# A change to a kernel

A Trainium2 kernel in raw Bass. Each change is traced through the code before it is run; then its result is given, and at the end why.

## The kernel

This version passes the check below. Parts that the changes do not touch are left out, as marked.

~~~python
import math
from contextlib import ExitStack
import concourse.bass as bass
from concourse import mybir
F32 = mybir.dt.float32
BF16 = mybir.dt.bfloat16
FP16 = mybir.dt.float16
I32 = mybir.dt.int32
I16 = mybir.dt.int16
I8 = mybir.dt.int8
U16 = mybir.dt.uint16
U8 = mybir.dt.uint8
ALU = mybir.AluOpType
ACT = mybir.ActivationFunctionType
AX = mybir.AxisListType
ds = bass.ds
P = 128
BANK = 512
ROUND = 1.5 * 2.0 ** 23
EPS = 1e-5
TINY_SCALE = 1e-8
MX = 32
BIAS_ROWS = 96
MX_FLOOR = 2.0 ** -119
class Steps:
    def __init__(self, eng, sem, base=0):
        self.eng, self.sem, self.value = eng, sem, base
    def then_wait(self, ins):
        ins.then_inc(self.sem, 1)
        self.value = self.value + 1
        self.eng.wait_ge(self.sem, self.value)
class Phase:
# ... lines 33 to 39 left out
    def sb(self, name, shape, dt=F32):
        return self.stack.enter_context(self.nc.sbuf_tensor(f"{self.name}_{name}", shape, dt))
    def ps(self, name, shape, dt=F32):
        return self.stack.enter_context(self.nc.psum_tensor(f"{self.name}_{name}", shape, dt))
    def sem(self, name):
        return self.stack.enter_context(self.nc.semaphore(f"{self.name}_{name}"))
    def block(self):
        return self.stack.enter_context(self.nc.Block())
def over(ap, n):
    return ap.unsqueeze(2).to_broadcast([ap.shape[0], ap.shape[1], n])
def make_identities(nc, ident, identf):
    with Phase(nc, "ident") as ph:
# ... lines 52 to 54 left out
        def _(pool):
            for m in (ident, identf):
                nc.gpsimd.memset(m[:], 0.0).then_inc(cleared, 1)
            pool.wait_ge(cleared, 2)
            for m in (ident, identf):
# ... lines 60 to 62 left out
WORDS = 13
def prepare(nc, A, ident, identf, arena, scales, v_scale, q_dram, k_dram, v_dram, weights):
    K, T, C, F, H, HD = A.K, A.T, A.C, A.F, A.H, A.HD
    CC, FC = C // P, F // P
    KT, QT = -(-K // P), T // P
    FULL, REST = K // P, K % P
    PAIRS = FULL // 2
    assert KT == FULL + 1 and FULL % 2 == 0
    BYTE_TILES = 2 * WORDS
# ... lines 72 to 80 stand in the diff
        return t // 2 + t % 2 * WORDS if t < BYTE_TILES else t
# ... lines 82 to 88 stand in the diff
    mid, lo, b_parts = (late_places(BIAS_FIRST + (F + C) + i * (F + C) // 2, (F + C) // 2, BF16)[0:BIAS_ROWS]
                        for i in range(3))
    assert BIAS_FIRST + (F + C) * 5 // 2 <= W_FIRST
    w = [late_places(W_FIRST + i * PIECE, PIECE) for i in range(2)]
    wq8 = late_places(W_FIRST + 2 * PIECE, PIECE // 4, I8)
    wi = late_places(W_FIRST + 2 * PIECE + PIECE // 4, PIECE // 2, BF16)
    assert W_FIRST + 2 * PIECE + PIECE * 3 // 4 <= KT * C
    with Phase(nc, "p") as ph:
        wkv = ph.sb("wkv", [P, CC, 2 * C])
# ... lines 98 to 105 stand in the diff
        k8 = ph.sb("k8", [P, C], I8)
        kq = ph.sb("kq", [P, C])
        rest1 = ph.sb("rest1", [P, C])
        vabs = ph.sb("vabs", [P, C])
# ... lines 110 to 122 stand in the diff
        v8 = ctx_words[:, 0:HEAD // 2].bitcast(I8).rearrange("p (u t d) -> p u t d", u=2, d=HD)
# ... lines 124 to 136 stand in the diff
        steps_sem, set_up = ph.sem("vector_steps"), ph.sem("set_up")
        cT_ready, cT_copied = ph.sem("cT_ready"), ph.sem("cT_copied")
        k_ready, k_taken, v_ready, v_taken = (ph.sem(n) for n in ("k_ready", "k_taken", "v_ready", "v_taken"))
        kq_ready, hi_ready, rest_ready, mid_ready, lo_ready = (
            ph.sem(n) for n in ("kq_ready", "hi_ready", "rest_ready", "mid_ready", "lo_ready"))
        vabs_ready, vmax_done = ph.sem("vabs_ready"), ph.sem("vmax_done")
        kT_ready, kT_copied = ph.sem("kT_ready"), ph.sem("kT_copied")
# ... lines 144 to 152 stand in the diff
        v_stored = [ph.sem("even_v_stored"), ph.sem("odd_v_stored")]
        block = ph.block()
        def after_first(eng, sem, value):
            if value > 0:
                eng.wait_ge(sem, value)
        def rows(t):
            return REST if t == FULL else P
        def heads(ap):
            return ap.rearrange("p (h d) -> p h d", d=HD)
        def of_head(h):
            return v32[:, :, h * HD:(h + 1) * HD]
        def inverse_of(h, tiles):
            return inv_v[:, h * HD:(h + 1) * HD].unsqueeze(1).to_broadcast([P, tiles, HD])
        def piece_at(t, delay):
# ... lines 167 to 173 stand in the diff
                b = g % 3
                if g < PAIRS:
                    sp.dma_start(ctx[:, b], A.ctx[2 * g * P:2 * (g + 1) * P, :].rearrange(
                        "(i p) c -> p i c", p=P)).then_inc(c_loaded[b], 16)
                else:
                    sp.dma_start(ctx[0:REST, b, 0, :], A.ctx[FULL * P:K, :]).then_inc(c_loaded[b], 16)
            def load_piece(n):
                if n >= 2:
                    sp.wait_ge(w_bytes, n - 1)
                if n < PIECES // 2:
                    rows_of = A.w1[n * (PIECE // C) * P:(n + 1) * (PIECE // C) * P, :]
                    sp.dma_start(w[n % 2].rearrange("p (i c) -> p i c", c=C),
                                 rows_of.rearrange("(i p) c -> p i c", p=P)).then_inc(w_loaded[n % 2], 16)
                else:
                    i = n - PIECES // 2
                    sp.dma_start(w[n % 2], A.w2[i * P:(i + 1) * P, :]).then_inc(w_loaded[n % 2], 16)
            def store_piece(n):
                sp.wait_ge(w_copied, 2 * n + 2)
# ... lines 192 to 218 stand in the diff
                    store_keys(g - 1)
                if g >= 2 and g % 2 == 0 and g // 2 + 1 < PIECES:
# ... lines 221 to 238 stand in the diff
        def _(pool):
            def differences(t):
                r = rows(t)
                pool.wait_ge(hi_ready, t + 1)
                after_first(pool, mid_ready, t)
                after_first(pool, lo_ready, t)
                nc.gpsimd.tensor_tensor(rest1[0:r, :], kq[0:r, :], parts[0:r, 0, :], ALU.subtract).then_inc(rest_ready, 1)
                pool.wait_ge(mid_ready, t + 1)
                pool.wait_ge(rest_ready, t + 1)
                nc.gpsimd.tensor_tensor(parts[0:r, 2, :], rest1[0:r, :], parts[0:r, 1, :],
                                        ALU.subtract).then_inc(lo_ready, 1)
            for t in range(KT):
                differences(t)
            pool.wait_ge(vmax_done, KT + 1)
            nc.gpsimd.partition_all_reduce(v_scale[:], v_scale[:], P, bass.bass_isa.ReduceOp.max).then_inc(reduced, 1)
            pool.wait_ge(inv_ready, 1)
            for h in range(1, H, 2):
                for part in range(V_PARTS):
                    some = of_head(h)[:, part * KT // V_PARTS:(part + 1) * KT // V_PARTS, :]
# ... lines 258 to 285 stand in the diff
                last.then_inc(kT_ready, 1)
            def turn_weights(n, half):
                pe.wait_ge(wi_ready, n + 1)
                after_first(pe, w_copied, 2 * n + half)
                for i in range(8):
                    q = 8 * half + i
# ... lines 292 to 359 stand in the diff
                    place_of = stage[:, g % 2].rearrange("p n (k e) -> p n k e", e=2)[:, :, :, t % 2]
                else:
                    place_of = stage[:, g % 2, :, t % 2 * P:t % 2 * P + r]
                nc.scalar.activation(place_of[:, 0:8], ps_t[:, 0, :, 0:r], ACT.Copy)
                nc.scalar.activation(place_of[:, 8:12], ps_t[:, 1, 0:4, 0:r], ACT.Copy).then_inc(kT_copied, 1)
# ... lines 365 to 402 stand in the diff
                else:
                    act.wait_ge(v_scaled, V_PARTS * (h // 2 + 1))
                    after_first(act, v16_ready, h - 1)
                    nc.scalar.activation(v8[:, 1], of_head(h), ACT.Copy).then_inc(v_bytes, 1)
                    act.wait_ge(v_bytes, h // 2 + 1)
                after_first(act, v_stored[h % 2], 16 * (h // 2))
                nc.scalar.activation(v16[:, h % 2], v8[:, h % 2], ACT.Copy).then_inc(v16_ready, 1)
# ... lines 410 to 443 stand in the diff
                                                               ALU.mult, ALU.max))
                steps.then_wait(nc.vector.reciprocal(inv[0:r, :], kscale[0:r, :]))
                steps.then_wait(nc.vector.tensor_tensor(heads(k8[0:r, :]), heads(kf[0:r, :]),
                                                        over(inv[0:r, :], HD), ALU.mult))
                after_first(dve, rest_ready, t)
                nc.vector.tensor_tensor(heads(kq[0:r, :]), heads(k8[0:r, :]), over(kscale[0:r, :], HD),
                                        ALU.mult).then_inc(kq_ready, 1)
                dve.wait_ge(kq_ready, t + 1)
            def take_values(t):
                r = rows(t)
                if t == BIAS_TILE:
                    dve.wait_ge(b_stored, 16)
                if t == W_TILE:
                    dve.wait_ge(w_turned, 2 * PIECES)
                if t == FULL:
                    steps.then_wait(nc.vector.memset(v32[:, FULL, :], 0.0))
                dve.wait_ge(v_ready, t + 1)
                nc.vector.tensor_tensor(v32[0:r, place(t), :], ps_v[0:r, t % 2, :], bkv[0:r, C:2 * C],
                                        ALU.add).then_inc(v_taken, 1)
            def largest_value(t):
                r = rows(t)
                dve.wait_ge(vabs_ready, t + 1)
                dve.wait_ge(vmax_done, t + 1)
                nc.vector.tensor_tensor(v_scale[0:r, :], v_scale[0:r, :], vabs[0:r, :], ALU.max).then_inc(vmax_done, 1)
            blocks = lambda ap: ap.rearrange("p (b k) -> p b k", k=MX)
            def powers(n):
                dve.wait_ge(w_loaded[n % 2], n // 2 * 16 + 16)
                steps.then_wait(nc.vector.tensor_reduce(power[:], blocks(w[n % 2]), AX.X, ALU.max,
                                                        apply_absolute_value=True))
# ... lines 473 to 477 left out
            def weight_bytes(n):
                nc.vector.scalar_tensor_tensor(blocks(wq8), blocks(w[n % 2]), 32.0, over(inverse[:], MX),
                                               ALU.mult, ALU.mult).then_inc(w_bytes, 1)
            def weight_values(n):
                dve.wait_ge(w_bytes, n + 1)
                after_first(dve, w_turned, 2 * n)
                nc.vector.scalar_tensor_tensor(blocks(wi), blocks(wq8), 1.0 / 64.0, over(power[:], MX),
                                               ALU.mult, ALU.mult).then_inc(wi_ready, 1)
                dve.wait_ge(wi_ready, n + 1)
            def moments(t):
                if t % HALF_Q == 0:
                    dve.wait_ge(x_loaded[t // HALF_Q], 16)
                steps.then_wait(nc.vector.bn_stats(stats[:], x_tile(t)))
                steps.then_wait(nc.vector.bn_aggr(mv[:, t // HALF_Q, t % HALF_Q, :], stats[:]))
            def variances(i):
                nc.vector.tensor_scalar(var_eps[:, i, :], mv[:, i, :, 1], EPS, None, ALU.add).then_inc(var_ready, 1)
                dve.wait_ge(var_ready, i + 1)
            def deviations(i):
                a, r, v = rec[:, i, :], root[:, i, :], var_eps[:, i, :]
                dve.wait_ge(root_ready, i + 1)
                steps.then_wait(nc.vector.reciprocal(a, r))
                steps.then_wait(nc.vector.tensor_tensor(a, a, v, ALU.mult))
                steps.then_wait(nc.vector.tensor_tensor(a, a, r, ALU.add))
                steps.then_wait(nc.vector.tensor_scalar(a, a, 0.5, None, ALU.mult))
                steps.then_wait(nc.vector.reciprocal(rstd[:, i, :], a))
            def normalise(t):
                i, s = t // HALF_Q, t % HALF_Q
                nc.vector.tensor_scalar(x_tile(t), x_tile(t), mv[:, i, s, 0:1], rstd[:, i, s:s + 1],
                                        ALU.subtract, ALU.mult).then_inc(xn_ready, 1)
            nc.vector.memset(v_scale[:], 0.0).then_inc(vmax_done, 1)
            nc.vector.memset(floor[:], MX_FLOOR).then_inc(set_up, 1)
            nc.vector.memset(exponent[:], 0x7F800000).then_inc(set_up, 1)
            nc.vector.memset(b_parts, 0.0).then_inc(set_up, 1)
# ... lines 511 to 519 stand in the diff
                if piece_at(t, 1) is not None:
                    powers(piece_at(t, 1))
                if piece_at(t, 2) is not None:
# ... lines 523 to 577 stand in the diff
    ROWS = H * QT
    KT = -(-K // P)
    KP = KT * P
    FULL, REST = K // P, K % P
    PAIRS = ROWS // 2
# ... lines 583 to 590 left out
    V_PARTS = {1: (0, 13), 2: (13, 26), 3: (26, 39), 4: (39, KT)}
# ... lines 592 to 607 left out
    with Phase(nc, "a") as ph:
# ... lines 609 to 617 left out
        bias = ph.sb("bias", [P, 2])
# ... lines 619 to 633 left out
        def after_first(eng, sem, value):
            if not isinstance(value, int) or value > 0:
                eng.wait_ge(sem, value)
# ... lines 637 to 651 left out
        def _(pe):
            def scores(row, c, b, slot, q):
                after_first(pe, scores_taken, row * NCH + (c - 1))
                for n0 in range(0, size[c], BANK):
                    w = min(BANK, size[c] - n0)
                    last = nc.tensor.matmul(ps_s[:, b, n0:n0 + w], q,
# ... lines 658 to 660 left out
            def values(row, u, v_slot, part):
                lo, hi = V_PARTS[part]
# ... lines 663 to 667 left out
                for j in range(lo, hi):
                    last = nc.tensor.matmul(ps_o[:, u, 0:HD], nT[:, u, j, :], v_head[:, v_slot, j, :],
# ... lines 670 to 714 left out
        def _(act):
# ... lines 716 to 734 left out
            def exponent(row, u):
                act.wait_ge(bias_ready, row + 1)
                for half, out in enumerate((n8[:, u, :], n16[:, u, 0:K - HALF])):
                    after_first(act, turned[u][half], (row - u) * 8)
                    nc.scalar.activation(out, s_row[:, u, keys_of_half[half]], ACT.Exp, scale=row_scale[:, u, 0:1],
                                         bias=bias[:, u:u + 1],
# ... lines 741 to 800 left out
def finish(nc, A, identf, ident, arena, attn, zinv, v_scale, wp, vectors, wp_loaded, weights, out):
    T, C, F, H, HD = A.T, A.C, A.F, A.H, A.HD
    NT, CC, FC = T // P, C // P, F // P
# ... lines 804 to 816 left out
    parts = view((F + C) // 2, BF16)[0:BIAS_ROWS]
# ... lines 818 to 822 left out
    with Phase(nc, "f") as ph:
# ... lines 824 to 829 left out
        eps, half = ph.sb("eps", [P, 4]), ph.sb("half", [P, 4])
# ... lines 831 to 850 left out
        x_loaded = [ph.sem(f"x{i}_loaded") for i in range(4)]
        w1_loaded, w2_loaded, parts_loaded = ph.sem("w1_loaded"), ph.sem("w2_loaded"), ph.sem("parts_loaded")
        set_up, column_turned, column_ready, wp_scaled = (
            ph.sem(n) for n in ("set_up", "column_turned", "column_ready", "wp_scaled"))
# ... lines 855 to 865 left out
        def after_first(eng, sem, value):
            if value > 0:
                eng.wait_ge(sem, value)
# ... lines 869 to 925 left out
        def _(pe):
            def turn_heads(k):
# ... lines 928 to 931 left out
                for j in range(CC):
                    last = nc.tensor.transpose(ps_a[:, j, :], scaled[:, k % 2, j * P:(j + 1) * P], identf[:])
                last.then_inc(aT_ready, 1)
            def project(k):
                if k is None:
                    return
                pe.wait_ge(aT_copied, k + 1)
                after_first(pe, x1_ready, k)
                for j in range(CC):
                    last = nc.tensor.matmul(ps_p[:], aT[:, k % 2, j, :], wp[:, j, :],
                                            start=(j == 0), stop=(j == CC - 1))
                last.then_inc(p_ready, 1)
            def turn_hidden(k):
# ... lines 945 to 948 left out
                for j in range(CC):
                    last = nc.tensor.transpose(ps_h[:, j, :], hq[:, k % 2, j * P:(j + 1) * P], ident[:])
                last.then_inc(hT_ready, 1)
            def up(t):
# ... lines 953 to 955 left out
                for n in range(NB):
# ... lines 957 to 959 left out
                    for j in range(CC):
                        last = nc.tensor.matmul(ps_u[:, n % 2, :], hT[:, t % 2, j, :],
                                                w1[:, j, n * BANK:(n + 1) * BANK], start=False, stop=(j == CC - 1))
                    last.then_inc(up_ready, 1)
            def down(t):
# ... lines 965 to 967 left out
                for i in range(2):
                    after_first(pe, gT_copied, 2 * t + i - 1)
                    for j in range(8 * i, 8 * i + 8):
                        last = nc.tensor.transpose(ps_g[:, i, j - 8 * i, :], gq[:, t % 2, j * P:(j + 1) * P], ident[:])
# ... lines 972 to 974 left out
                for i in range(2):
                    pe.wait_ge(gT_copied, 2 * t + i + 1)
                    for j in range(8 * i, 8 * i + 8):
                        last = nc.tensor.matmul(ps_y[:], gT[:, t % 2, j, :], w2[:, j, :],
# ... lines 979 to 1057 left out
            def roots(i):
                act.wait_ge(var_ready, i + 1)
                nc.scalar.activation(root[:, i % 2, :], var_eps[:, i % 2, :], ACT.Sqrt).then_inc(root_ready, 1)
# ... lines 1061 to 1170 left out
def build(nc, A, out):
    T, K, C, F, H = A.T, A.K, A.C, A.F, A.H
    NT = T // P
    NK = -(-K // P)
    q_dram = nc.dram_tensor("q_transposed", (C, T), BF16, kind="Internal").ap()
# ... lines 1176 to 1180 left out
    with ExitStack() as stack:
        def sb(name, shape, dt=F32):
            return stack.enter_context(nc.sbuf_tensor(name, shape, dt))
        ident, identf = sb("ident", [P, P], BF16), sb("identf", [P, P])
        make_identities(nc, ident, identf)
        scales = sb("scales", [P, NT, H, 2])
        v_scale = sb("v_scale", [P, C])
        arena = sb("arena", [P, NK * C])
        prepare(nc, A, ident, identf, arena[:], scales, v_scale, q_dram, k_dram, v_dram, (w1_dram, w2_dram, bias_dram))
        with ExitStack() as attn_scope:
            attn = attn_scope.enter_context(nc.sbuf_tensor("attn", [P, NT, C], F32))
            zinv = attn_scope.enter_context(nc.sbuf_tensor("zinv", [P, H * NT], F32))
            wp = attn_scope.enter_context(nc.sbuf_tensor("wp", [P, C // P, C], F32))
# ... lines 1194 to 1203 left out
        self.ctx = t["ctx_2048"].rearrange("b t c -> (b t) c")
        self.wq, self.bq = t["L0_xattn_Wq"], t["L0_xattn_bq"]
        self.wkv, self.bkv = t["L0_xattn_Wkv"], t["L0_xattn_bkv"]
# ... lines 1207 to 1209 left out
        self.T, self.C = self.x.shape
        self.K = self.ctx.shape[0]
        self.F = self.w1.shape[0]
        self.H = 16
        self.HD = self.C // self.H
# ... lines 1215 to 1231 left out
~~~

## The check

Each version is built for the chip and then run in the instruction-level simulator with its race detector on. The run must end, and the outputs must be finite and agree with the reference within bounds. A version can fail by a data race, a semaphore race, a deadlock, NaN or inf, wrong values, a read of memory that it has not written, or a refusal by the build. The simulator fills memory that was never written with NaN and refuses most reads of bytes that still belong to an earlier tile.

## Change 1, to the kernel above

~~~diff
--- before.py
+++ after.py
@@ -72,9 +72,18 @@
     PIECE = 2048
     PIECES = 2 * F * C // P // PIECE
     B = PIECE // MX
-    X_TILE = 32
     V_PARTS = 3
     HALF_Q = QT // 2
+    FIRST_QUERY, SECOND_X = 22, 38
+    STATISTICS, PER_TILE = [10, 40], [1, 2]
+    ITEMS = []
+    for tile in range(KT):
+        ITEMS.append(("k", tile))
+        if FIRST_QUERY <= tile < FIRST_QUERY + QT and (tile - FIRST_QUERY) % 2 == 0:
+            ITEMS.append(("q", (tile - FIRST_QUERY) // 2))
+    ITEMS += [("q", t) for t in range(HALF_Q, QT)]
+    N = len(ITEMS)
+    item_of = {item: i for i, item in enumerate(ITEMS)}
     w1_dram, w2_dram, bias_dram = weights
     v32 = arena.rearrange("p (t c) -> p t c", c=C)
     def place(t):
@@ -82,7 +91,7 @@
     def late_places(first, words, dt=F32):
         v = arena[:, first:first + words]
         return v if dt == F32 else v.bitcast(dt)
-    BIAS_FIRST, BIAS_TILE = BYTE_TILES * C, BYTE_TILES
+    BIAS_FIRST, BIAS_TILE, BIAS_STEP = BYTE_TILES * C, BYTE_TILES, 4
     W_TILE = 39
     W_FIRST = W_TILE * C
     bias = late_places(BIAS_FIRST, F + C)[0:BIAS_ROWS]
@@ -98,8 +107,7 @@
         bkv = ph.sb("bkv", [P, 2 * C])
         wq = ph.sb("wq", [P, CC, C])
         bq = ph.sb("bq", [P, C])
-        x_first = ph.sb("x_first", [P, HALF_Q, C])
-        x_second = wkv[:].rearrange("p j n -> p (j n)").rearrange("p (t c) -> p t c", c=C)
+        x = ph.sb("x", [P, HALF_Q, C])
         ctx = ph.sb("ctx", [P, 3, 2, C])
         ctxT = ph.sb("ctxT", [P, 2, CC, P])
         kf = ph.sb("kf", [P, C])
@@ -110,13 +118,14 @@
         parts = ph.sb("parts", [P, 3, C], BF16)
         stage = ph.sb("stage", [P, 2, 3 * CC, 2 * P], BF16)
         amax, kscale, inv = (ph.sb(n, [P, H]) for n in ("amax", "kscale", "inv"))
-        wT = ph.sb("wT", [P, 2, PIECE], BF16)
+        wT = ph.sb("wT", [P, PIECE], BF16)
         power, inverse, floor = (ph.sb(n, [P, B]) for n in ("power", "inverse", "floor"))
         exponent = ph.sb("exponent", [P, B], I32)
         stats = ph.sb("stats", [P, 6])
         mv = ph.sb("mv", [P, 2, HALF_Q, 2])
         var_eps, root, rec, rstd = (ph.sb(n, [P, 2, HALF_Q]) for n in ("var_eps", "root", "rec", "rstd"))
         qiT = ph.sb("qiT", [P, 2, CC, P], BF16)
+        qi = ph.sb("qi", [P, 2, C], BF16)
         inv_v = ph.sb("inv_v", [P, C])
         ctx_words = ctx[:].rearrange("p b i c -> p (b i c)")
         HEAD = KT * HD
@@ -124,13 +133,14 @@
         v16 = ctx_words[:, HEAD // 2:HEAD // 2 + HEAD].bitcast(FP16).rearrange("p (u t d) -> p u t d", u=2, d=HD)
         tiny, per_127, minus, root_hd = (ph.sb(n, [P, H]) for n in ("tiny", "per_127", "minus", "root_hd"))
         magic = ph.sb("magic", [P, 1])
-        qf, qi = kf, parts[:, 0, :]
+        qf = kf
         ps_c = ph.ps("ps_c", [P, CC, P])
         ps_k = ph.ps("ps_k", [P, 2, C])
         ps_v = ph.ps("ps_v", [P, 2, C])
         ps_t = ph.ps("ps_t", [P, 2, 8, P], BF16)
         ps_w = ph.ps("ps_w", [P, 8, P], BF16)
-        wkv_loaded, wq_loaded, bias_loaded = ph.sem("wkv_loaded"), ph.sem("wq_loaded"), ph.sem("bias_loaded")
+        wk_loaded, wv_loaded, wq_loaded, bias_loaded = (
+            ph.sem(n) for n in ("wk_loaded", "wv_loaded", "wq_loaded", "bias_loaded"))
         c_loaded = [ph.sem(f"ctx{i}_loaded") for i in range(3)]
         w_loaded = [ph.sem("even_w_loaded"), ph.sem("odd_w_loaded")]
         x_loaded = [ph.sem("first_x_loaded"), ph.sem("second_x_loaded")]
@@ -144,9 +154,9 @@
         k_stored = [ph.sem("even_k_stored"), ph.sem("odd_k_stored")]
         b_ready, b_stored = ph.sem("bias_ready"), ph.sem("bias_stored")
         w_bytes, wi_ready, w_turned, w_copied = (ph.sem(n) for n in ("w_bytes", "wi_ready", "w_turned", "w_copied"))
-        w_stored = [ph.sem("even_w_stored"), ph.sem("odd_w_stored")]
+        w_stored = ph.sem("w_stored")
         var_ready, root_ready, xn_ready = ph.sem("var_ready"), ph.sem("root_ready"), ph.sem("xn_ready")
-        qi_ready, qiT_ready, qiT_copied = ph.sem("qi_ready"), ph.sem("qiT_ready"), ph.sem("qiT_copied")
+        qi_ready, qiT_copied = ph.sem("qi_ready"), ph.sem("qiT_copied")
         q_stored = [ph.sem("even_q_stored"), ph.sem("odd_q_stored")]
         reduced, inv_ready = ph.sem("reduced"), ph.sem("inv_ready")
         v8_ready, v_scaled, v_bytes, v16_ready = (ph.sem(n) for n in ("v8_ready", "v_scaled", "v_bytes", "v16_ready"))
@@ -167,7 +177,7 @@
             n = (t - delay) // 4
             return n if (t - delay) % 4 == 0 and 0 <= n < PIECES else None
         def x_tile(t):
-            return x_first[:, t, :] if t < HALF_Q else x_second[:, t - HALF_Q, :]
+            return x[:, t % HALF_Q, :]
         @block.sync
         def _(sp):
             def load_ctx(g):
@@ -192,27 +202,39 @@
                 if n < PIECES // 2:
                     out = w1_dram.rearrange("p (j i k) -> p j i k", j=CC, k=P)[:, :, 4 * n:4 * n + 4, :]
                     sp.dma_start(out.rearrange("p j i k -> p j (i k)"),
-                                 wT[:, n % 2, :].rearrange("p (j o) -> p j o", j=CC)).then_inc(w_stored[n % 2], 16)
+                                 wT[:].rearrange("p (j o) -> p j o", j=CC)).then_inc(w_stored, 16)
                 else:
                     i = n - PIECES // 2
                     sp.dma_start(w2_dram.rearrange("p (j c) -> p j c", c=C)[:, :, i * P:(i + 1) * P],
-                                 wT[:, n % 2, :].rearrange("p (j k) -> p j k", k=P)).then_inc(w_stored[n % 2], 16)
+                                 wT[:].rearrange("p (j k) -> p j k", k=P)).then_inc(w_stored, 16)
             def store_keys(g):
-                sp.wait_ge(kT_copied, min(2 * g + 2, KT))
+                sp.wait_ge(kT_copied, item_of["k", min(2 * g + 1, FULL)] + 1)
                 w_ = 2 * P if g < PAIRS else REST
                 sp.dma_start(k_cols[:, :, 2 * g * P:2 * g * P + w_], stage[:, g % 2, :, 0:w_]).then_inc(k_stored[g % 2], 16)
             k_cols = k_dram.rearrange("s (j p) n -> p (s j) n", p=P)
+            def load_x(half):
+                sp.dma_start(x[:], A.x[half * HALF_Q * P:(half + 1) * HALF_Q * P, :].rearrange(
+                    "(t p) c -> p t c", p=P)).then_inc(x_loaded[half], 16)
+            def store_query(t):
+                sp.wait_ge(qiT_copied, t + 1)
+                sp.dma_start(q_dram.rearrange("(j p) t -> p j t", p=P)[:, :, t * P:(t + 1) * P],
+                             qiT[:, t % 2]).then_inc(q_stored[t % 2], 16)
             load_ctx(0)
-            sp.dma_start(bkv[:], A.bkv.partition_broadcast(P)).then_inc(wkv_loaded, 16)
             load_ctx(1)
-            load_ctx(2)
-            load_piece(0)
-            load_piece(1)
             for g in range(PAIRS):
-                sp.wait_ge(cT_ready, 2 * g + 2)
+                sp.wait_ge(cT_ready, item_of["k", 2 * g + 1] + 1)
+                if g == 0:
+                    load_ctx(2)
+                    load_piece(0)
                 if g + 3 <= PAIRS:
                     load_ctx(g + 3)
-                if g == 0:
+                if g == 1:
+                    load_piece(1)
+                    sp.dma_start(wq[:], A.wq.rearrange("(j p) n -> p j n", p=P)).then_inc(wq_loaded, 16)
+                    sp.dma_start(bq[:], A.bq.partition_broadcast(P)).then_inc(wq_loaded, 16)
+                if g == 2:
+                    load_x(0)
+                if g == BIAS_STEP // 2 + 4:
                     sp.wait_ge(b_ready, 1)
                     sp.dma_start(bias_dram, b_parts).then_inc(b_stored, 16)
                 if g >= 1:
@@ -221,18 +243,19 @@
                     load_piece(g // 2 + 1)
                 if g >= 3 and (g - 3) % 2 == 0 and (g - 3) // 2 < PIECES:
                     store_piece((g - 3) // 2)
-            sp.wait_ge(v_ready, KT)
-            sp.dma_start(x_second, A.x[HALF_Q * P:T, :].rearrange("(t p) c -> p t c", p=P)).then_inc(x_loaded[1], 16)
+                if 0 <= 2 * g - FIRST_QUERY - 4 < QT:
+                    store_query((2 * g - FIRST_QUERY - 4) // 2)
+                if 2 * g == SECOND_X:
+                    sp.wait_ge(cT_ready, item_of["q", HALF_Q - 1] + 1)
+                    load_x(1)
             store_keys(PAIRS - 1)
             store_keys(PAIRS)
-            for t in range(QT):
-                sp.wait_ge(qiT_copied, t + 1)
-                sp.dma_start(q_dram.rearrange("(j p) t -> p j t", p=P)[:, :, t * P:(t + 1) * P],
-                             qiT[:, t % 2]).then_inc(q_stored[t % 2], 16)
+            for t in range(HALF_Q, QT):
+                store_query(t)
             for i in range(2):
                 sp.wait_ge(q_stored[i], 16 * (QT // 2))
-                sp.wait_ge(w_stored[i], 16 * (PIECES // 2))
                 sp.wait_ge(v_stored[i], 16 * (H // 2))
+            sp.wait_ge(w_stored, 16 * PIECES)
             sp.wait_ge(k_stored[0], 16 * ((PAIRS + 2) // 2))
             sp.wait_ge(k_stored[1], 16 * ((PAIRS + 1) // 2))
         @block.gpsimd
@@ -258,28 +281,49 @@
                     nc.gpsimd.tensor_tensor(some, some, inverse_of(h, KT // V_PARTS), ALU.mult).then_inc(v_scaled, 1)
         @block.tensor
         def _(pe):
-            def turn_ctx(t):
+            def turn_in(i):
+                kind, t = ITEMS[i]
+                r = rows(t) if kind == "k" else P
+                after_first(pe, cT_copied, i)
+                if kind == "k":
+                    if t % 2 == 0:
+                        pe.wait_ge(c_loaded[t // 2 % 3], t // 6 * 16 + 16)
+                    source = ctx[0:r, t // 2 % 3, t % 2, :]
+                else:
+                    pe.wait_ge(xn_ready, t + 1)
+                    source = x_tile(t)
+                for j in range(CC):
+                    last = nc.tensor.transpose(ps_c[:, j, 0:r], source[:, j * P:(j + 1) * P], identf[0:r, 0:r])
+                last.then_inc(cT_ready, 1)
+            def product(out, i, r, weights):
+                for j in range(CC):
+                    last = nc.tensor.matmul(out, ctxT[:, i % 2, j, 0:r], weights[:, j],
+                                            start=(j == 0), stop=(j == CC - 1))
+                return last
+            def project(i):
+                kind, t = ITEMS[i]
+                pe.wait_ge(cT_copied, i + 1)
+                after_first(pe, k_taken, i - 1)
+                if kind == "q":
+                    product(ps_k[:, i % 2, :], i, P, wq[:]).then_inc(k_ready, 1)
+                    return
                 r = rows(t)
-                if t % 2 == 0:
-                    pe.wait_ge(c_loaded[t // 2 % 3], t // 6 * 16 + 16)
-                after_first(pe, cT_copied, t)
-                for j in range(CC):
-                    last = nc.tensor.transpose(ps_c[:, j, 0:r], ctx[0:r, t // 2 % 3, t % 2, j * P:(j + 1) * P],
-                                               identf[0:r, 0:r])
-                last.then_inc(cT_ready, 1)
-            def project(t):
-                r = rows(t)
-                pe.wait_ge(cT_copied, t + 1)
-                for ps, ready, taken, col in ((ps_k, k_ready, k_taken, 0), (ps_v, v_ready, v_taken, C)):
-                    after_first(pe, taken, t - 1)
+                product(ps_k[0:r, i % 2, :], i, r, wkv[:, :, 0:C]).then_inc(k_ready, 1)
+                if t == 0:
+                    pe.wait_ge(wv_loaded, 16)
+                after_first(pe, v_taken, t - 1)
+                product(ps_v[0:r, t % 2, :], i, r, wkv[:, :, C:2 * C]).then_inc(v_ready, 1)
+            def turn_out(i):
+                kind, t = ITEMS[i]
+                after_first(pe, kT_copied, i)
+                if kind == "q":
+                    pe.wait_ge(qi_ready, t + 1)
                     for j in range(CC):
-                        last = nc.tensor.matmul(ps[0:r, t % 2, :], ctxT[:, t % 2, j, 0:r],
-                                                wkv[:, j, col:col + C], start=(j == 0), stop=(j == CC - 1))
-                    last.then_inc(ready, 1)
-            def turn_parts(t):
+                        last = nc.tensor.transpose(ps_t[:, 0, j, :], qi[:, t % 2, j * P:(j + 1) * P], ident[:])
+                    last.then_inc(kT_ready, 1)
+                    return
                 r = rows(t)
                 pe.wait_ge(lo_ready, t + 1)
-                after_first(pe, kT_copied, t)
                 for n in range(3 * CC):
                     last = nc.tensor.transpose(ps_t[:, n // 8, n % 8, 0:r],
                                                parts[0:r, n // CC, (n % CC) * P:(n % CC + 1) * P], ident[0:r, 0:r])
@@ -292,68 +336,49 @@
                     src = q % 4 * C + q // 4 * P if n < PIECES // 2 else q * P
                     last = nc.tensor.transpose(ps_w[:, i, :], wi[:, src:src + P], ident[:])
                 last.then_inc(w_turned, 1)
-            pe.wait_ge(wkv_loaded, 32)
-            turn_ctx(0)
-            for t in range(KT):
-                if t + 1 < KT:
-                    turn_ctx(t + 1)
-                project(t)
-                if t >= 1:
-                    turn_parts(t - 1)
+            turn_in(0)
+            pe.wait_ge(wk_loaded, 16)
+            for i in range(N):
+                kind, t = ITEMS[i]
+                if i + 1 < N:
+                    turn_in(i + 1)
+                if (kind, t) == ("q", 0):
+                    pe.wait_ge(wq_loaded, 32)
+                project(i)
+                if i >= 1:
+                    turn_out(i - 1)
                 for half in range(2):
-                    if piece_at(t, 4 + half) is not None:
+                    if kind == "k" and piece_at(t, 4 + half) is not None:
                         turn_weights(piece_at(t, 4 + half), half)
-            def turn_x(t):
-                pe.wait_ge(xn_ready, t + 1)
-                pe.wait_ge(cT_copied, KT + t)
-                for j in range(CC):
-                    last = nc.tensor.transpose(ps_c[:, j, :], x_tile(t)[:, j * P:(j + 1) * P], identf[:])
-                last.then_inc(cT_ready, 1)
-            def project_query(t):
-                n = KT + t
-                pe.wait_ge(cT_copied, n + 1)
-                pe.wait_ge(k_taken, n - 1)
-                for j in range(CC):
-                    last = nc.tensor.matmul(ps_k[:, n % 2, :], ctxT[:, n % 2, j, :], wq[:, j, :],
-                                            start=(j == 0), stop=(j == CC - 1))
-                last.then_inc(k_ready, 1)
-            def turn_query(t):
-                pe.wait_ge(qi_ready, t + 1)
-                after_first(pe, qiT_copied, t - 1)
-                for j in range(CC):
-                    last = nc.tensor.transpose(ps_t[:, t % 2, j, :], qi[:, j * P:(j + 1) * P], ident[:])
-                last.then_inc(qiT_ready, 1)
-            pe.wait_ge(wq_loaded, 32)
-            turn_x(0)
-            turn_parts(KT - 1)
-            project_query(0)
-            turn_x(1)
-            project_query(1)
-            pe.wait_ge(kT_copied, KT)
-            for t in range(QT):
-                if t + 2 < QT:
-                    turn_x(t + 2)
-                    project_query(t + 2)
-                turn_query(t)
+            turn_out(N - 1)
         @block.scalar
         def _(act):
-            def copy_c(n):
-                r = rows(n) if n < KT else P
-                act.wait_ge(cT_ready, n + 1)
-                nc.scalar.activation(ctxT[:, n % 2, :, 0:r], ps_c[:, :, 0:r], ACT.Copy).then_inc(cT_copied, 1)
+            def copy_in(i):
+                kind, t = ITEMS[i]
+                r = rows(t) if kind == "k" else P
+                act.wait_ge(cT_ready, i + 1)
+                nc.scalar.activation(ctxT[:, i % 2, :, 0:r], ps_c[:, :, 0:r], ACT.Copy).then_inc(cT_copied, 1)
             def parts_of(t):
                 r = rows(t)
                 act.wait_ge(kq_ready, t + 1)
-                after_first(act, kT_ready, t)
+                if t:
+                    act.wait_ge(kT_ready, item_of["k", t - 1] + 1)
                 nc.scalar.activation(parts[0:r, 0, :], kq[0:r, :], ACT.Copy).then_inc(hi_ready, 1)
                 act.wait_ge(v_taken, t + 1)
                 act.wait_ge(vmax_done, t + 1)
                 nc.scalar.activation(vabs[0:r, :], v32[0:r, place(t), :], ACT.Abs).then_inc(vabs_ready, 1)
                 act.wait_ge(rest_ready, t + 1)
                 nc.scalar.activation(parts[0:r, 1, :], rest1[0:r, :], ACT.Copy).then_inc(mid_ready, 1)
-            def copy_parts(t):
+            def copy_out(i):
+                kind, t = ITEMS[i]
+                act.wait_ge(kT_ready, i + 1)
+                if kind == "q":
+                    after_first(act, q_stored[t % 2], 16 * (t // 2))
+                    nc.scalar.activation(qiT[:, t % 2], ps_t[:, 0, 0:CC, :], ACT.Copy).then_inc(qiT_copied, 1)
+                    act.wait_ge(qiT_copied, t + 1)
+                    act.sem_inc(kT_copied, 1)
+                    return
                 r, g = rows(t), t // 2
-                act.wait_ge(kT_ready, t + 1)
                 if t % 2 == 0:
                     after_first(act, k_stored[g % 2], 16 * (g // 2))
                 if t < BYTE_TILES:
@@ -365,38 +390,20 @@
             def copy_weights(n, half):
                 act.wait_ge(w_turned, 2 * n + half + 1)
                 if half == 0:
-                    after_first(act, w_stored[n % 2], 16 * (n // 2))
-                nc.scalar.activation(wT[:, n % 2, half * 8 * P:(half + 1) * 8 * P].rearrange("p (i k) -> p i k", k=P),
+                    after_first(act, w_stored, 16 * n)
+                nc.scalar.activation(wT[:, half * 8 * P:(half + 1) * 8 * P].rearrange("p (i k) -> p i k", k=P),
                                      ps_w[:], ACT.Copy).then_inc(w_copied, 1)
             def roots(i):
                 act.wait_ge(var_ready, i + 1)
                 nc.scalar.activation(root[:, i, :], var_eps[:, i, :], ACT.Sqrt).then_inc(root_ready, 1)
-            act.dma_start(wkv[:], A.wkv.rearrange("(j p) n -> p j n", p=P)).then_inc(wkv_loaded, 16)
+            wkv_rows = A.wkv.rearrange("(j p) n -> p j n", p=P)
+            act.dma_start(wkv[:, :, 0:C], wkv_rows[:, :, 0:C]).then_inc(wk_loaded, 16)
+            act.dma_start(bkv[:], A.bkv.partition_broadcast(P)).then_inc(wk_loaded, 16)
+            act.dma_start(wkv[:, :, C:2 * C], wkv_rows[:, :, C:2 * C]).then_inc(wv_loaded, 16)
+            copy_in(0)
+            copy_in(1)
             act.dma_start(bias[:, 0:F], A.b1.partition_broadcast(BIAS_ROWS)).then_inc(bias_loaded, 16)
             act.dma_start(bias[:, F:F + C], A.b2.partition_broadcast(BIAS_ROWS)).then_inc(bias_loaded, 16)
-            act.dma_start(wq[:], A.wq.rearrange("(j p) n -> p j n", p=P)).then_inc(wq_loaded, 16)
-            act.dma_start(bq[:], A.bq.partition_broadcast(P)).then_inc(wq_loaded, 16)
-            act.dma_start(x_first[:], A.x[0:HALF_Q * P, :].rearrange("(t p) c -> p t c", p=P)).then_inc(x_loaded[0], 16)
-            copy_c(0)
-            copy_c(1)
-            for t in range(KT):
-                parts_of(t)
-                if t + 2 < KT:
-                    copy_c(t + 2)
-                if t >= 1:
-                    copy_parts(t - 1)
-                for half in range(2):
-                    if piece_at(t, 4 + half) is not None:
-                        copy_weights(piece_at(t, 4 + half), half)
-                if t == X_TILE + HALF_Q:
-                    roots(0)
-            copy_c(KT)
-            copy_parts(KT - 1)
-            copy_c(KT + 1)
-            def copy_query(t):
-                act.wait_ge(qiT_ready, t + 1)
-                after_first(act, q_stored[t % 2], 16 * (t // 2))
-                nc.scalar.activation(qiT[:, t % 2], ps_t[:, t % 2, 0:CC, :], ACT.Copy).then_inc(qiT_copied, 1)
             def round_values(h):
                 if h % 2 == 0:
                     act.wait_ge(v8_ready, h // 2 + 1)
@@ -410,34 +417,50 @@
             def store_values(h):
                 act.wait_ge(v16_ready, h + 1)
                 act.dma_start(v_dram[h], v16[:, h % 2].rearrange("p t d -> p (t d)")).then_inc(v_stored[h % 2], 16)
-            for t in range(QT):
-                if t == 2:
-                    roots(1)
-                if t + 2 < QT:
-                    copy_c(KT + t + 2)
-                copy_query(t)
-                if t >= 1:
-                    store_values(t - 1)
-                round_values(t)
-            store_values(QT - 1)
+            for i in range(N):
+                kind, t = ITEMS[i]
+                if kind == "k":
+                    parts_of(t)
+                if i + 2 < N:
+                    copy_in(i + 2)
+                if i >= 1:
+                    copy_out(i - 1)
+                if kind == "k":
+                    for half in range(2):
+                        if piece_at(t, 4 + half) is not None:
+                            copy_weights(piece_at(t, 4 + half), half)
+                    for half in range(2):
+                        if t == STATISTICS[half] + HALF_Q // PER_TILE[half]:
+                            roots(half)
+                else:
+                    for h in range(2 * (t - HALF_Q) - 1, 2 * (t - HALF_Q) + 1):
+                        if h >= 0:
+                            round_values(h)
+                            store_values(h)
+            copy_out(N - 1)
+            round_values(H - 1)
+            store_values(H - 1)
         @block.vector
         def _(dve):
             steps = Steps(dve, steps_sem)
-            def split_bias():
-                dve.wait_ge(bias_loaded, 32)
-                dve.wait_ge(set_up, 8)
-                steps.then_wait(nc.vector.tensor_copy(mid, bias))
-                nc.vector.tensor_copy(b_parts[0:1, :], mid[0:1, :])
-                steps.then_wait(nc.vector.tensor_tensor(bias, bias, mid, ALU.subtract))
-                steps.then_wait(nc.vector.tensor_copy(mid, bias))
-                nc.vector.tensor_copy(b_parts[32:33, :], mid[32:33, :])
-                steps.then_wait(nc.vector.tensor_tensor(lo, bias, mid, ALU.subtract))
-                nc.vector.tensor_copy(b_parts[64:65, :], lo[64:65, :]).then_inc(b_ready, 1)
+            def split_bias(step):
+                if step == 0:
+                    dve.wait_ge(bias_loaded, 32)
+                    steps.then_wait(nc.vector.tensor_copy(mid, bias))
+                if step == 1:
+                    nc.vector.tensor_copy(b_parts[0:1, :], mid[0:1, :])
+                    steps.then_wait(nc.vector.tensor_tensor(bias, bias, mid, ALU.subtract))
+                if step == 2:
+                    steps.then_wait(nc.vector.tensor_copy(mid, bias))
+                    nc.vector.tensor_copy(b_parts[32:33, :], mid[32:33, :])
+                if step == 3:
+                    steps.then_wait(nc.vector.tensor_tensor(lo, bias, mid, ALU.subtract))
+                    nc.vector.tensor_copy(b_parts[64:65, :], lo[64:65, :]).then_inc(b_ready, 1)
             def split(t):
-                r = rows(t)
-                dve.wait_ge(k_ready, t + 1)
-                nc.vector.tensor_tensor(kf[0:r, :], ps_k[0:r, t % 2, :], bkv[0:r, 0:C], ALU.add).then_inc(k_taken, 1)
-                dve.wait_ge(k_taken, t + 1)
+                r, i = rows(t), item_of["k", t]
+                dve.wait_ge(k_ready, i + 1)
+                nc.vector.tensor_tensor(kf[0:r, :], ps_k[0:r, i % 2, :], bkv[0:r, 0:C], ALU.add).then_inc(k_taken, 1)
+                dve.wait_ge(k_taken, i + 1)
                 steps.then_wait(nc.vector.tensor_reduce(amax[0:r, :], heads(kf[0:r, :]), AX.X, ALU.max,
                                                         apply_absolute_value=True))
                 steps.then_wait(nc.vector.scalar_tensor_tensor(kscale[0:r, :], amax[0:r, :], 1.0 / 127.0, tiny[0:r, :],
@@ -511,9 +534,46 @@
             for constant, value in ((tiny, TINY_SCALE), (per_127, 1.0 / 127.0), (minus, -1.0), (root_hd, HD ** -0.5),
                                     (magic, ROUND)):
                 nc.vector.memset(constant[:], value).then_inc(set_up, 1)
-            dve.wait_ge(wkv_loaded, 32)
-            split_bias()
-            for t in range(KT):
+            def query(t):
+                i = item_of["q", t]
+                qh = heads(qf[:])
+                if t == 0:
+                    dve.wait_ge(wq_loaded, 32)
+                dve.wait_ge(k_ready, i + 1)
+                nc.vector.tensor_tensor(qf[:], ps_k[:, i % 2, :], bq[:], ALU.add).then_inc(k_taken, 1)
+                dve.wait_ge(k_taken, i + 1)
+                steps.then_wait(nc.vector.tensor_reduce(amax[:], qh, AX.X, ALU.max, apply_absolute_value=True))
+                steps.then_wait(nc.vector.scalar_tensor_tensor(amax[:], amax[:], HD ** -0.5, per_127[:],
+                                                               ALU.mult, ALU.mult))
+                nc.vector.scalar_tensor_tensor(scales[:, t, :, 1], amax[:], TINY_SCALE, minus[:], ALU.max, ALU.mult)
+                nc.vector.tensor_tensor(scales[:, t, :, 0], amax[:], tiny[:], ALU.max)
+                steps.then_wait(nc.vector.tensor_tensor(inv[:], amax[:], tiny[:], ALU.max))
+                steps.then_wait(nc.vector.reciprocal(inv[:], inv[:]))
+                steps.then_wait(nc.vector.tensor_tensor(inv[:], inv[:], root_hd[:], ALU.mult))
+                steps.then_wait(nc.vector.tensor_tensor(qh, qh, over(inv[:], HD), ALU.mult))
+                if t >= 2:
+                    dve.wait_ge(kT_ready, item_of["q", t - 2] + 1)
+                nc.vector.scalar_tensor_tensor(qi[:, t % 2, :], qf[:], ROUND, magic[:].to_broadcast([P, C]),
+                                               ALU.add, ALU.subtract).then_inc(qi_ready, 1)
+                dve.wait_ge(qi_ready, t + 1)
+            def value_bytes(h):
+                after_first(dve, v16_ready, h - 1)
+                nc.vector.tensor_tensor(v8[:, 0], of_head(h), inverse_of(h, KT), ALU.mult).then_inc(v8_ready, 1)
+            def scale_of_values():
+                dve.wait_ge(reduced, 1)
+                steps.then_wait(nc.vector.tensor_scalar(v_scale[:], v_scale[:], 1.0 / 127.0, TINY_SCALE, ALU.mult, ALU.max))
+                nc.vector.reciprocal(inv_v[:], v_scale[:]).then_inc(inv_ready, 1)
+                dve.wait_ge(inv_ready, 1)
+            dve.wait_ge(set_up, 8)
+            dve.wait_ge(wk_loaded, 32)
+            for kind, t in ITEMS:
+                if kind == "q":
+                    if t == HALF_Q:
+                        scale_of_values()
+                    query(t)
+                    if t >= HALF_Q:
+                        value_bytes(2 * (t - HALF_Q))
+                    continue
                 split(t)
                 take_values(t)
                 largest_value(t)
@@ -523,55 +583,20 @@
                     weight_bytes(piece_at(t, 2))
                 if piece_at(t, 3) is not None:
                     weight_values(piece_at(t, 3))
-                if 0 <= t - X_TILE < HALF_Q:
-                    moments(t - X_TILE)
-                if t == X_TILE + HALF_Q:
-                    variances(0)
-                if t == X_TILE + HALF_Q + 1:
-                    deviations(0)
-                if 0 <= t - (X_TILE + HALF_Q + 1) < HALF_Q:
-                    normalise(t - (X_TILE + HALF_Q + 1))
-            def query(t):
-                n = KT + t
-                qh = heads(qf[:])
-                dve.wait_ge(k_ready, n + 1)
-                nc.vector.tensor_tensor(qf[:], ps_k[:, n % 2, :], bq[:], ALU.add).then_inc(k_taken, 1)
-                dve.wait_ge(k_taken, n + 1)
-                steps.then_wait(nc.vector.tensor_reduce(amax[:], qh, AX.X, ALU.max, apply_absolute_value=True))
-                steps.then_wait(nc.vector.scalar_tensor_tensor(amax[:], amax[:], HD ** -0.5, per_127[:],
-                                                               ALU.mult, ALU.mult))
-                nc.vector.scalar_tensor_tensor(scales[:, t, :, 1], amax[:], TINY_SCALE, minus[:], ALU.max, ALU.mult)
-                nc.vector.tensor_tensor(scales[:, t, :, 0], amax[:], tiny[:], ALU.max)
-                steps.then_wait(nc.vector.tensor_tensor(inv[:], amax[:], tiny[:], ALU.max))
-                steps.then_wait(nc.vector.reciprocal(inv[:], inv[:]))
-                steps.then_wait(nc.vector.tensor_tensor(inv[:], inv[:], root_hd[:], ALU.mult))
-                steps.then_wait(nc.vector.tensor_tensor(qh, qh, over(inv[:], HD), ALU.mult))
-                after_first(dve, qiT_ready, t)
-                nc.vector.scalar_tensor_tensor(qi, qf[:], ROUND, magic[:].to_broadcast([P, C]),
-                                               ALU.add, ALU.subtract).then_inc(qi_ready, 1)
-                dve.wait_ge(qi_ready, t + 1)
-            def value_bytes(h):
-                after_first(dve, v16_ready, h - 1)
-                nc.vector.tensor_tensor(v8[:, 0], of_head(h), inverse_of(h, KT), ALU.mult).then_inc(v8_ready, 1)
-            dve.wait_ge(reduced, 1)
-            steps.then_wait(nc.vector.tensor_scalar(v_scale[:], v_scale[:], 1.0 / 127.0, TINY_SCALE, ALU.mult, ALU.max))
-            nc.vector.reciprocal(inv_v[:], v_scale[:]).then_inc(inv_ready, 1)
-            dve.wait_ge(inv_ready, 1)
-            dve.wait_ge(kT_ready, KT)
-            for t in range(QT):
-                if 1 <= t <= 2:
-                    for s in range(HALF_Q // 2):
-                        moments(HALF_Q + (t - 1) * (HALF_Q // 2) + s)
-                if t == 2:
-                    variances(1)
-                query(t)
-                if t == 2:
-                    deviations(1)
-                if 2 <= t < 2 + HALF_Q // 2:
-                    for s in range(2):
-                        normalise(HALF_Q + 2 * (t - 2) + s)
-                if t % 2 == 0:
-                    value_bytes(t)
+                if 0 <= t - BIAS_STEP < 8 and (t - BIAS_STEP) % 2 == 0:
+                    split_bias((t - BIAS_STEP) // 2)
+                for half, per_tile in enumerate(PER_TILE):
+                    step, last = t - STATISTICS[half], HALF_Q // per_tile
+                    if 0 <= step < last:
+                        for n in range(per_tile):
+                            moments(half * HALF_Q + per_tile * step + n)
+                    if step == last:
+                        variances(half)
+                    if step == last + 1:
+                        deviations(half)
+                    if last + 1 <= step < 2 * last + 1:
+                        for n in range(per_tile):
+                            normalise(half * HALF_Q + per_tile * (step - last - 1) + n)
 def attention(nc, A, arena, q_dram, k_dram, v_dram, scales, attn, zinv, wp, vectors, wp_loaded):
     T, K, C, H, HD = A.T, A.K, A.C, A.H, A.HD
     QT = T // P
~~~

### Trace

1. The hunks in order.
 - Constants: `X_TILE` goes; `FIRST_QUERY`, `STATISTICS`, `PER_TILE`, `ITEMS`, `item_of` and `BIAS_STEP` come in.
 - Buffers: `x` replaces `x_first`/`x_second`; `wT` becomes single; `qi` gets its own two slots.
 - Semaphores: `wkv_loaded` splits into `wk_loaded` and `wv_loaded`; `w_stored` becomes single; `qiT_ready` goes.
 - SP: loads are delayed; query stores and `load_x(1)` move into the pair loop.
 - PE: `turn_in`, `product`, `project` and `turn_out` run over items.
 - ACT: the wkv and bkv DMAs are issued first; `copy_in`/`copy_out` and value rounding run over items.
 - DVE: `split_bias` in four steps, `query` interleaved, statistics by tile.

2. Sizes. `place_of[:, 8:12]` gives 3*CC = 12, so CC = 4 and C = 512. H = 16 and HD = 32. F = 2048 by the 16 transposes in `down`. The old loop rounded H = 16 heads over QT, so QT = 16 and HALF_Q = 8. `V_PARTS` of `(39, KT)`, FULL even and KT divisible by 3 fit KT = 51, PAIRS = 25. PIECES = 8.
 Items: k0..k22 are 0..22, q_j is 23+3j for j = 0..7 (q7 = 44), k50 is 58, q8..q15 are 59..66, N = 67.
 SBUF: `wT` loses 4 KiB per partition, `qi` adds 2 KiB, and `x` is the size of `x_first`. Space falls.

3. Weight loading. ACT issues
 `act.dma_start(wkv[:, :, 0:C], ...).then_inc(wk_loaded, 16)` and directly after
 `act.dma_start(bkv[:], ...).then_inc(wk_loaded, 16)`.
 Nothing is waited for between them, so both are in flight on one semaphore, total 32. DVE has `dve.wait_ge(wk_loaded, 32)`, which needs both. PE has `turn_in(0)` and then `pe.wait_ge(wk_loaded, 16)`.
 Can the 16 be made of something other than the wkv load? The Trainium skill's DMA page says completion is not FIFO per issuing engine, and that a shared semaphore can reach a count from increments of both DMAs in flight. All 16 of bkv's increments, or 8 and 8, satisfy it. PE's first `product(ps_k[0:r, ...], wkv[:, :, 0:C])` may then read wkv bytes not yet landed. No other wait intervenes: `cT_copied` concerns ctx, and `k_taken` is skipped at i = 0. The old code waited for 32 on PE. This suspicion stays open as a fault: different increments can meet the wait.

4. The V half: `pe.wait_ge(wv_loaded, 16)` at t = 0, with one DMA on that semaphore. It closes. `wq_loaded` takes two DMAs, and both PE and DVE wait for 32. `bias_loaded` likewise is waited for at 32.

5. Single `wT`. `copy_weights` half 0 has `after_first(act, w_stored, 16 * n)`. Piece n copies at t = 4n+4 and 4n+5; `store_piece(n)` runs at g = 2n+3 after `w_copied` 2n+2. The next store cannot start before the last has landed, since its copy waits for that. For n = 1, ACT at k8 waits for 16, and SP stores piece 0 at g = 3, needing k7 turned and `w_copied` 2. No cycle and no mixed increments.

6. PE and ACT over items. Is `ctxT[:, i % 2]` overwritten by `copy_in(i + 2)` before `project(i)` has read it when item i is a query with no `parts_of`? `copy_in` waits `cT_ready` i+3, posted by `turn_in(i + 2)`, which PE issues in trip i+1 after `project(i)`. The TensorE page says matmuls complete in program order. Closed.
 `ps_c` is held by `after_first(pe, cT_copied, i)`; `ps_k[:, i % 2]` by `k_taken` i-1; `ps_t` by `kT_copied` i.

7. `kT_copied` for queries is raised by `act.sem_inc(kT_copied, 1)` on the sequencer. Can it precede the activation? `act.wait_ge(qiT_copied, t + 1)` stands before it, and that increment is attached to the activation. ACT is strict FIFO, so earlier key copies are complete too. Closed. `qi[:, t % 2]` is reused after `dve.wait_ge(kT_ready, item_of["q", t - 2] + 1)`.

8. First query. Moments run at t = 10..17, `variances(0)` at 18, `roots(0)` on ACT at 18, `deviations(0)` at 19, `normalise` at 19..26. `turn_in(23)` for q0 comes in PE trip 22 and needs `xn_ready` 1, given at t = 19. q7 needs 8, given at t = 26, and is turned in trip 43.
 Second half: moments 40..43, root at 44, normalise 45..48; q8 is turned in trip 58. `load_x(1)` at g = 19 waits `cT_ready` 45, so q7's transpose has read `x`. `moments(8)` waits `x_loaded[1]`. These close.

9. Stores on SP. Query stores 0..7 are at g = 13..20. `copy_out` of q2 at ACT trip 30 needs store 0; SP at g = 13 needs k27 (item 30) turned, which PE does in trip 29, and `store_keys(12)` needs `kT_copied` 28. Both precede. The last queries store after `store_keys(PAIRS)`, with `kT_copied` 59 reached at ACT trip 59. q10's copy needs store 8, then possible. No cycle.

10. Bias. `split_bias` runs at t = 4, 6, 8, 10 after `set_up` 8; SP stores at g = 6 after `b_ready`. `take_values(26)` waits `b_stored`. The early DVE wait `w_loaded[0]` at t = 1 is met by SP's g = 0, which needs only k1 turned. `load_piece(2)` at g = 2 needs `w_bytes` 1 from t = 2. Closed.

11. Values. `v8` and `v16` lie in `ctx`, 2448 of 3072 words. The first write to them is DVE's, to `v8[:, 0]` after `query(8)`, when every ctx transpose is behind `k_ready`. ACT at q9 rounds heads 1 and 2; `value_bytes(2)` waits `v16_ready` 1, which exists by then. `v_stored` guards each `v16` slot. The final waits count 128 for `w_stored` and for each `q_stored` and `v_stored`. Closed.

12. Weighing. The schedule, slot reuse and counts hold. One fault remains, and it comes at the very start: PE's wait for 16 on `wk_loaded` while two unordered DMAs each add 16. The detector should name it as a wait that different increments can meet; the unordered read of `wkv` by the first matmul is the same fault seen in memory. The chance of passing rests on the two same-queue DMAs being treated as ordered.

Verdict before the run: it fails with a semaphore race (chance of passing: 20 in 100).

### Result

The version failed with a semaphore race.

~~~text
SemaphoreRace: PE (I-648) waits for semaphore $102 p_wk_loaded >= 16, which can be met by Activation (I-2644) (incremented it to 16) and also by Activation (I-2645) (incremented it to 32): on hardware the wait may pass after either.
~~~

## Trying a fix

Step 3 found it: `p_wk_loaded` is raised by I-2644 (to 16) and I-2645 (to 32), the two ACT loads of `wkv[:, :, 0:C]` and `bkv`, while PE waits for 16. PE has to count both, 32, as DVE does; that needs no further semaphore.

~~~diff
--- before.py
+++ after.py
@@ -338,5 +338,5 @@
                 last.then_inc(w_turned, 1)
             turn_in(0)
-            pe.wait_ge(wk_loaded, 16)
+            pe.wait_ge(wk_loaded, 32)
             for i in range(N):
                 kind, t = ITEMS[i]
~~~

At 32 every increment of both loads is needed, so the first product follows the key weights whichever load lands first. Both loads are issued before ACT's first wait, so no cycle arises, and the V half keeps its own semaphore. No buffer or count changes. The other two-load semaphores are already waited for at 32. What remains is a fault that the early stop hid in the interleaved queries, the single `wT` or left-out lines. Chance of passing: 79 in 100.

The patched version passed the check.

The pass confirms that a PE wait for both increments removes the reported race and that no second fault was hidden behind it in the simulator; the patched version was not run on a chip. The patch cures the fault but orders a little more than needed: "PE has to count both" holds only while the two loads share a semaphore, and PE never reads `bkv`. Its first product gives up its overlap with the `bkv` load. A semaphore for `bkv` alone, with DVE's wait moved to it, would also do.

## Why change 1 failed

The deciding rule is in the Trainium skill's DMA page: two DMAs in flight that share a semaphore can fill each other's count, and completion is not FIFO per issuing engine. Only the full total says that a given one of them has landed. A run on the chip could read stale bytes: that page reports such reads on trn2, in one test program, from this pattern. Before the change PE waited for the full total of its two DMAs on `wkv_loaded`.

The trace in hindsight. The forecast was right, and by the real cause; step 3 decides the case and holds. Recounted: 51 key and 16 query items give N = 67; q7 is item 44, k50 item 58; `v8` and `v16` take 816 + 1632 = 2448 of 3072 words. Step 2 infers C = 512, QT = 16, KT = 51 and PIECES = 8 partly from printed uses, since the shapes themselves are not printed. The pass of the patched version settles for the checker the doubts closed in steps 4 to 11. It also agrees with step 12, which left one fault.

To carry over. When a wait stands on a semaphore that several DMAs increment, check that every increment the value leaves out is ordered after the wait or after the increments that the wait counts. Where the DMAs are unordered, wait for their full total or give the awaited DMA a semaphore to itself.
